# A change to a kernel

A Trainium2 kernel in Tile. Each change is traced through the code before it is run; then its result is given, and at the end why.

## The inputs

From the reference program:

~~~python
kernel_name = 'mk_adj_resnorm_d2_adj_256_4917a7'
_drawn_inputs = setup_inputs
def setup_inputs(seed: int = 0):
    np.random.seed(seed)
    _w = jnp.asarray
    def _rec_inputs():
        import jax
        import jax.numpy as jnp
        _gk = jax.random.key(seed)
        x = -0.0002928 + 1 * jax.random.normal(jax.random.fold_in(_gk, 1), (8, 2048, 256), jnp.float32)
        _a = jax.random.bernoulli(jax.random.fold_in(_gk, 2), 0.00390625, (2048, 2048))
        _a = jnp.logical_or(_a, jnp.swapaxes(_a, -1, -2))
        _a = jnp.logical_or(_a, jnp.eye(2048, dtype=bool))
        adj = _a.astype(jnp.int32)
        return x, adj
    x, adj = _rec_inputs()
    def _L0_gnn_setup():
        import jax, jax.numpy as jnp
        import numpy as np
        ALPHA = 0.2
        NEG_INF = -1000000000000.0
        key = jax.random.key(seed)
        k1, k2, k3, k4, k5 = jax.random.split(key, 5)
        B, N, C_in, C_out = (8, 2048, 256, 256)
        inp = jax.random.normal(k1, (B, N, C_in), dtype=jnp.float32)
        adj = jax.random.randint(k2, (N, N), 0, 2, dtype=jnp.int32)
        limit = 1.414 * np.sqrt(6.0 / (C_in + C_out))
        W1 = jax.random.uniform(k3, (C_in, C_out), jnp.float32, -limit, limit)
        W2 = jax.random.uniform(k4, (C_in, C_out), jnp.float32, -limit, limit)
        W3 = jax.random.uniform(k5, (C_in, C_out), jnp.float32, -limit, limit)
        return {'inp': inp, 'adj': adj, 'W1': W1, 'W2': W2, 'W3': W3}
    _L0_gnn_all = _L0_gnn_setup()
    _L0_gnn_in = {k: v for k, v in _L0_gnn_all.items() if k in ('W1', 'W2', 'W3', )}
    del _L0_gnn_all
    def _L1_gnn_setup():
        import jax, jax.numpy as jnp
        import numpy as np
        IN_DIM = 256
        OUT_DIM = 64
        NUM_HEADS = 4
        ALPHA = 0.2
        NEG_INF = -9000000000000000.0
        key = jax.random.key(seed)
        k1, k2, k3, k4 = jax.random.split(key, 4)
        B, N = (4, 2048)
        h = jax.random.normal(k1, (B, N, IN_DIM), dtype=jnp.float32)
        adj = jax.random.randint(k2, (N, N), 0, 2, dtype=jnp.int32)
        W = jax.random.normal(k3, (IN_DIM, NUM_HEADS * OUT_DIM), dtype=jnp.float32) * (1.0 / np.sqrt(IN_DIM))
        a = jax.random.normal(k4, (2 * OUT_DIM,), dtype=jnp.float32) * (1.0 / np.sqrt(2 * OUT_DIM))
        return {'h': h, 'adj': adj, 'W': W, 'a': a}
    _L1_gnn_all = _L1_gnn_setup()
    _L1_gnn_in = {k: v for k, v in _L1_gnn_all.items() if k in ('W', 'a', )}
    del _L1_gnn_all
    return {
        "x": x,
        "adj": adj,
        "L0_gnn_W1": _L0_gnn_in["W1"],
        "L0_gnn_W2": _L0_gnn_in["W2"],
        "L0_gnn_W3": _L0_gnn_in["W3"],
        "L1_gnn_W": _L1_gnn_in["W"],
        "L1_gnn_a": _L1_gnn_in["a"],
    }
def setup_inputs(seed=0):
    import zlib
    import numpy as np
    out = dict(_drawn_inputs(seed))
    spreads = {}
    factors = {}
    for name, (base, spread) in spreads.items():
        noise = np.random.default_rng([zlib.crc32(name.encode()), seed]).standard_normal(out[name].shape)
        drawn = base * np.exp(spread * noise) if base else spread * noise
        out[name] = jnp.asarray(drawn.astype(out[name].dtype))
    for name, factor in factors.items():
        out[name] = (out[name] * factor).astype(out[name].dtype)
    return out
~~~

## The kernel

This version passes the check below. Parts that the changes do not touch are left out, as marked.

~~~python
import math
# ... lines 2 to 7 stand in the diff
from concourse.bass import ts
from concourse.masks import make_identity
from concourse._compat import with_exitstack
F32 = mybir.dt.float32
BF16 = mybir.dt.bfloat16
I32 = mybir.dt.int32
I16 = mybir.dt.int16
I8 = mybir.dt.int8
AF = mybir.ActivationFunctionType
ALU = mybir.AluOpType
AX = mybir.AxisListType
PSUM = bass.MemoryType.PSUM
AT = bass.IndirectOffsetOnAxis
P = 128
ALPHA = 0.2
EPS = 1e-5
H = 4
D = 64
MASKED = -127.0
DOWN = 2.0**-60
UP = 2.0**60
LOWEST = -3.0e38
SLOTS = (36, 24, 22, 21, 20, 19, 19, 18, 17, 17, 16, 15, 15, 14, 13, 12)
CHUNK = 2
RING = 16
# ... lines 33 to 39 stand in the diff
class Weights:
    def __init__(self, nc, const, tmp, ps_tile, w1, w2, w3, wq, a, C, tag):
        KC = C // P
        self.ident = const.tile([P, P], F32, tag="ident", name=f"{tag}ident")
        make_identity(nc, self.ident)
        self.mhalf = const.tile([P, 1], F32, tag="mhalf", name=f"{tag}mhalf")
        nc.gpsimd.memset(self.mhalf, -0.5)
        self.roots = const.tile([P, 2], F32, tag="roots", name=f"{tag}roots")
        nc.gpsimd.memset(self.roots[:, 0:1], EPS)
        nc.gpsimd.memset(self.roots[:, 1:2], -math.log(2.0) / 3.0)
        self.w3 = const.tile([P, KC, C], F32, tag="w3", name=f"{tag}w3_sb")
        self.sqs = const.tile([P, KC, C + 3 * H], F32, tag="wqs", name=f"{tag}wqs")
        self.wqs = self.sqs[:, :, H:]
        self.A = const.tile([P, KC, C], F32, tag="A", name=f"{tag}A")
        a_bc = const.tile([P, 2 * D], F32, tag="a_bc", name=f"{tag}a_bc")
        w12 = tmp.tile([P, 2, KC, C], F32, tag="t", name=f"{tag}w12")
        for t, src in ((w12[:, 0], w1), (w12[:, 1], w2), (self.w3, w3)):
            nc.scalar.dma_start(t, src.rearrange("(k p) d -> p k d", p=P))
# ... lines 58 to 60 left out
        self.of = nc, tmp, ps_tile, C, tag
    def products(self):
        nc, tmp, ps_tile, C, tag = self.of
        w12, a_bc = self.given
        KC = C // P
        wT = tmp.tile([P, 2, KC, C], F32, tag="t", name=f"{tag}wT")
        for i in range(2):
            pt = ps_tile(f"{tag}ps_w{i}")
            ptv = pt[:, : KC * C].rearrange("p (k d) -> p k d", k=KC)
            for kd in range(KC):
                for kc in range(KC):
                    nc.tensor.transpose(
                        ptv[:, kd, ts(kc, P)], w12[:, i, kc, ts(kd, P)], self.ident
                    )
            nc.vector.tensor_copy(wT[:, i], ptv)
        pa = ps_tile(f"{tag}ps_A")
        for kc in range(KC):
            for kd in range(KC):
                nc.tensor.matmul(
# ... lines 80 to 83 left out
                    stop=(kd == KC - 1),
                )
        nc.vector.tensor_copy(self.A, pa[:, : KC * C].rearrange("p (k d) -> p k d", k=KC))
        for k in range(KC):
            for j in range(2):
                prod = tmp.tile([P, H, D], F32, tag="t", name=f"{tag}wa_{k}_{j}")
                nc.vector.tensor_tensor(
                    prod,
                    self.wqs[:, k, :C].rearrange("p (h d) -> p h d", h=H),
                    a_bc[:, ts(j, D)].unsqueeze(1).to_broadcast([P, H, D]),
                    ALU.mult,
                )
                nc.vector.tensor_reduce(
                    self.wqs[:, k, C + (1 - j) * H : C + (2 - j) * H], prod, AX.X, ALU.add
                )
            nc.vector.tensor_copy(self.sqs[:, k, :H], self.wqs[:, k, C + H :])
    def rows_of(self, nc, const, j, C):
        self.wd = const.tile([P, C // P, P], F32, tag="wd", name="wd")
        nc.gpsimd.memset(self.wd, 0.0)
        for k in range(C // P):
            nc.vector.tensor_copy(
                self.wd[:, k, :].rearrange("p (h r) -> p h r", h=H)[:, :, 0],
                self.wqs[:, k, C + (1 - j) * H : C + (2 - j) * H],
            )
@with_exitstack
def fast_path(
# ... lines 110 to 115 left out
    w3: bass.AP,
# ... lines 117 to 120 left out
):
    nc = tc.nc
    B, N, C = x.shape
    NT = N // P
    KC = C // P
    HB = B // 2
    HC = HB * C
    MOST = 2 + max(SPLIT - 1, SLOTS[0] // 2)
    HG = HB * H
    HW = HC // 2
    CD = C + H
    QW = 2 * CD
    offs = [sum(SLOTS[:t]) for t in range(NT)]
    total = sum(SLOTS)
    const = ctx.enter_context(tc.tile_pool(name="const", bufs=1))
    ring = ctx.enter_context(tc.tile_pool(name="ring", bufs=RING))
    xop = ctx.enter_context(tc.tile_pool(name="xown", bufs=2))
    xrp = ctx.enter_context(tc.tile_pool(name="xres", bufs=3))
    gp = ctx.enter_context(tc.tile_pool(name="g", bufs=2))
    wp = ctx.enter_context(tc.tile_pool(name="wide", bufs=4))
    qp = ctx.enter_context(tc.tile_pool(name="q", bufs=1))
    hsp = ctx.enter_context(tc.tile_pool(name="hs", bufs=1))
    ep = ctx.enter_context(tc.tile_pool(name="e", bufs=3))
    dp = ctx.enter_context(tc.tile_pool(name="diag", bufs=4))
    sp = ctx.enter_context(tc.tile_pool(name="small", bufs=4))
    ps = ctx.enter_context(tc.tile_pool(name="ps", bufs=4, space=PSUM))
    psa = ctx.enter_context(tc.tile_pool(name="psa", bufs=4, space=PSUM))
    def ps_tile(name):
        return ps.tile([P, 512], F32, tag="ps", name=name)
    def acc_tile(name):
        return psa.tile([P, 512], F32, tag="acc", name=name)
    def ring_tile(name):
        return ring.tile([P, CHUNK * 2 * QW], F32, tag="ring", name=name)
    def wide_tile(name):
        return wp.tile([P, 2 * QW], F32, tag="t", name=name)
# ... lines 156 to 169 left out
    x1s = [tc.dram_tile([N, HC], F32, name=f"x1s_{h}") for h in range(2)]
    qg = [tc.dram_tile([N, 2 * QW], F32, name=f"qg_{h}") for h in range(2)]
    own_d = [tc.dram_tile([N, HG], F32, name=f"own_{h}") for h in range(2)]
# ... lines 173 to 177 left out
    ident = w.ident
    twice = const.tile([P, 64], F32, tag="twice", name="twice")
# ... lines 180 to 185 left out
    count = xrp.tile([P, N], I16, tag="xr", name="count")
# ... lines 187 to 196 left out
    junk = hsp.tile([P, N], BF16, tag="hs", name="junk")
# ... lines 198 to 215 left out
    for c in range(NT // 4):
        nc.vector.tensor_tensor(
            spread[:, ts(c, 512)].rearrange("p (t n) -> p t n", t=4),
            ident.unsqueeze(1).to_broadcast([P, 4, P]),
# ... lines 220 to 222 left out
        pk = ps_tile(f"ps_key_{c}")
        nc.tensor.matmul(pk, lhsT=ones, rhs=spread[:, ts(c, 512)], start=True, stop=True)
        nc.scalar.copy(keys[:, ts(c, 512)], pk)
# ... lines 226 to 231 left out
    for it in range(NT):
        if it % 2 == 0:
            nc.vector.tensor_scalar(
                junk1, keys, key[:, it : it + 1], 0.0, ALU.is_gt, ALU.add,
# ... lines 236 to 242 left out
        nc.vector.tensor_scalar(
            rank[:, it : it + 1], sign[:, i : i + 1], 0.5, 0.5 * (N - 1), ALU.mult, ALU.add
# ... lines 245 to 249 left out
    metas = wide_tile("metas")[:NT, : P * 8]
    nc.scalar.dma_start(metas, meta_d.rearrange("(t p) n -> t (p n)", p=P))
    ranked = const.tile([P, 2, NT], F32, tag="ranked", name="ranked")
    for i in range(2):
        pm = ps_tile(f"ps_meta_{i}")[:, :NT]
        nc.tensor.transpose(
            pm, metas.rearrange("t (p n) -> t n p", n=8)[:, i, :], ident[:NT, :NT]
# ... lines 257 to 271 left out
    for r in range(2):
        rr = slice(64 * r, 64 * r + 64)
        pr = ps_tile(f"ps_half_{r}")[:, :NT]
        for c in range(2):
            nc.tensor.matmul(
                pr[64 * c : 64 * c + 64],
                lhsT=ident[rr, rr],
# ... lines 279 to 284 left out
    nc.vector.scalar_tensor_tensor(orderP, orderR, 2.0, half, ALU.mult, ALU.add)
    setup.__exit__(None, None, None)
    ctx.enter_context(tc.manual_schedule(engines={mybir.EngineType.Pool}))
    def checks():
        worst = wide_tile("worst")[:, :P]
# ... lines 290 to 293 left out
        listless = wide_tile("listless")[:, :total]
        nc.vector.tensor_scalar(listless, neg, 0.0, 0.0, ALU.is_lt, ALU.add, accum_out=found)
        nc.vector.tensor_reduce(known, degs, AX.X, ALU.add)
        nc.vector.tensor_tensor(known, known, found, ALU.add)
# ... lines 298 to 300 left out
        pb = ps_tile("ps_bad")
        nc.tensor.transpose(pb[:, :P], worst, ident)
        yield
        most = const.tile([P, 1], F32, tag="most", name="most")
        nc.vector.tensor_reduce(most[0:1, :], pb[0:1, :P], AX.X, ALU.max)
        nc.vector.tensor_copy(flag, most[0:1, :])
        yield
        nc.vector.scalar_tensor_tensor(half, half, 2.0 * N, orderR, ALU.mult, ALU.add)
        for h in range(2):
            for j in range(2):
                nc.vector.tensor_scalar(
                    oidx[:, h, j], half, float((h * HB + j) * N), None, ALU.add
                )
    up = list(range(NT))[::-1]
    def statistics(y, name):
# ... lines 316 to 322 stand in the diff
        _, var = mv
        z = sp.tile([P, HB], F32, tag="z", name=f"z_{name}", bufs=2)
        nc.scalar.activation(z, var, AF.Ln, bias=w.roots[:, 0:1], scale=1.0 / C)
        nc.scalar.activation(z, z, AF.Exp, bias=w.roots[:, 1:2], scale=-0.5)
        return z
    def factors(mv, z, name):
        mean, var = mv
        rstd = sp.tile([P, HB], F32, tag="rstd", name=f"rstd_{name}")
        nc.vector.scalar_tensor_tensor(rstd, z, 1.0 / C, z, ALU.mult, ALU.mult)
        nc.vector.scalar_tensor_tensor(rstd, var, EPS * C, rstd, ALU.add, ALU.mult)
        nc.vector.scalar_tensor_tensor(
            rstd, rstd, 3.0 * 2.0 ** (-2.0 / 3.0), z, ALU.subtract, ALU.mult, reverse0=True
        )
        nmr = sp.tile([P, HB], F32, tag="nmr", name=f"nmr_{name}")
        nc.vector.scalar_tensor_tensor(nmr, mean, -1.0, rstd, ALU.mult, ALU.mult)
        return rstd, nmr
    def normalise(dst, y, b, rstd, nmr):
        nc.scalar.activation(
# ... lines 341 to 374 stand in the diff
            self.K = SLOTS[t]
            self.name = f"{layer}_{h}_{t}"
            n = self.K
            if layer == 0 and n >= SPLIT:
                n = CHUNK * ((n + 2) // (2 * CHUNK))
            elif n > RING * CHUNK * 3 // 4:
                n = -(-n // 2)
            self.parts = [(0, n), (n, self.K - n)][: 1 if n == self.K else 2]
# ... lines 383 to 394 stand in the diff
    def chunk_job(u, i, c):
        k0, K = u.parts[i]
        n = min(CHUNK, K - c * CHUNK)
        r = ring_tile(f"s_{u.name}_{i}_{c}")
        table = (xg, qg)[u.layer][u.h]
        rows = r[:, : CHUNK * table.shape[1]].rearrange("p (s w) -> p s w", s=CHUNK)
        for s in range(n):
            o = offs[u.t] + k0 + c * CHUNK + s
            gather(rows[:, s, :], table[:, :], idx[:, o : o + 1])
        u.chunks[i].append((rows, n, clock[0]))
    def pump():
        while jobs and credits[0] > 0 and jobs[0][0]():
            credits[0] -= 1
            jobs.popleft()[1]()
# ... lines 409 to 417 left out
    def neighbours(t):
        K, o = SLOTS[t], offs[t]
        while t not in loaded:
            yield
        at = clock[0] + 4
        while clock[0] < at:
# ... lines 424 to 428 left out
        some = sp.tile([P, 8 * BLOCKS], F32, tag="some", name=f"some_{t}", bufs=1)
# ... lines 430 to 435 left out
        m = sp.tile([P, 40], F32, tag="m", name=f"m_{t}", bufs=2)
# ... lines 437 to 442 left out
        far = sp.tile([P, 40], F32, tag="far", name=f"far_{t}", bufs=2)[:, :K]
        nc.vector.tensor_scalar(far, m[:, :K], 0.5, FAR, ALU.is_lt, ALU.mult)
        nc.vector.scalar_tensor_tensor(
            idx[:, o : o + K], m[:, :K], 1.0, far, ALU.subtract, ALU.add
        )
        listed[t] = True
    def own_rows(u):
        u.xo = xop.tile([P, HC], F32, tag="xo", name=f"xo_{u.name}")
        gather(u.xo, xg[u.h][:, :], order[:, u.t : u.t + 1])
    def before0(u):
        if u.xo is None:
            own_rows(u)
        xo = u.xo
        u.xr = xrp.tile([P, 2, HW], F32, tag="xr", name=f"xr_{u.name}")
        for r in range(2):
            for c in range(2):
                nc.sync.dma_start(
                    u.xr[64 * c : 64 * c + 64, r, :], xo[64 * r : 64 * r + 64, ts(c, HW)]
                )
# ... lines 462 to 474 stand in the diff
            yield 0
        for i, (k0, K) in enumerate(u.parts):
            n, o = f"{u.name}_{i}", offs[u.t] + k0
            last = i == len(u.parts) - 1
            if i == 0:
                both = ep.tile([P, 2, HB, MOST], F32, tag="e", name=f"e_{n}")
            e = both[:, i, :, : 1 + K + 1]
            for k in range(K):
                c, s = divmod(k, CHUNK)
                while len(u.chunks[i]) <= c:
                    yield 0
                while clock[0] < u.chunks[i][c][2] + 3:
                    yield 0
                rows = u.chunks[i][c][0]
                for b in range(HB):
                    jt = sp.tile([P, C], BF16, tag="j", name=f"j_{n}_{k}_{b}", bufs=4)
                    nc.vector.tensor_tensor_reduce(
                        out=jt,
                        in0=rows[:, s, ts(b, C)],
                        in1=u.g[:, ts(b, C)],
                        scale=1.0,
                        scalar=0.0,
                        op0=ALU.mult,
                        op1=ALU.add,
# ... lines 499 to 503 left out
            nc.vector.tensor_tensor(
                p, p, neg[:, o : o + K].unsqueeze(1).to_broadcast([P, HB, K]), ALU.add
            )
            v = p
            if i:
                v = e[:, :, : 1 + K]
                nc.vector.tensor_copy(e[:, :, 0], u.m[0])
            m = sp.tile([P, HG], F32, tag="m1", name=f"m_{n}")[:, :HB]
            u.m.append(m)
            nc.vector.tensor_reduce(m, v, AX.X, ALU.max)
# ... lines 514 to 521 stand in the diff
        sm = sp.tile([P, HG], F32, tag="s1", name=f"s_{u.name}_{i}")[:, :HB]
        if i:
            v = e[:, :, 1 : 2 + K]
            nc.vector.tensor_tensor(e[:, :, 1 + K], e[:, :, 0], u.s[0], ALU.mult)
        nc.vector.tensor_reduce(sm, v, AX.X, ALU.add)
        if i == len(u.parts) - 1:
            nc.vector.reciprocal(sm, sm)
            v = e[:, :, : 1 + K] if i else p
            nc.vector.tensor_tensor(
# ... lines 531 to 555 stand in the diff
        nc.vector.tensor_tensor(top, u.m[0], u.m[1], ALU.max)
        for i in range(2):
            nc.vector.tensor_tensor(f[:, i, :], u.m[i], top, ALU.subtract)
        nc.scalar.activation(f, f, AF.Exp)
        for i in range(2):
            nc.vector.tensor_tensor(u.s[i], u.s[i], f[:, i, :], ALU.mult)
        nc.vector.tensor_tensor(top, u.s[0], u.s[1], ALU.add)
        nc.vector.reciprocal(top, top)
        nc.vector.tensor_tensor(f, f, top.unsqueeze(1).to_broadcast([P, 2, G]), ALU.mult)
        fs = sp.tile([P, 2, 2, HG // 2], F32, tag="fs", name=f"fs_{u.name}", bufs=1)
        fs = fs[:, :, :, : G // 2]
        for r in range(2):
            rr = slice(64 * r, 64 * r + 64)
            pf = ps_tile(f"ps_f_{u.name}_{r}")[:, :G].rearrange("p (i g) -> p i g", i=2)
            for c in range(2):
                nc.tensor.matmul(
                    pf[64 * c : 64 * c + 64],
                    lhsT=ident[rr, rr],
# ... lines 574 to 578 left out
            nc.vector.tensor_copy(fs[:, :, r, :], pf)
        return fs
    def add_slot(acc, k, K, rows, diag):
        for j in range(1 if diag is None else 2):
            for c in range(2):
                for r in range(2):
                    rr = slice(64 * r, 64 * r + 64)
                    if diag is None:
                        out, lhsT = acc[r][64 * c : 64 * c + 64, :], ident[rr, rr]
                        rhs = rows[rr, ts(c, 2 * CD)].rearrange("p (j w) -> p j w", j=2)[:, :, :C]
                    else:
                        out, lhsT = acc[r][64 * c : 64 * c + 64, ts(j, C)], diag[rr, 2 * c + j, :]
                        rhs = rows[rr, ts(2 * c + j, C)]
                    nc.tensor.matmul(
                        out,
                        lhsT=lhsT,
                        rhs=rhs,
                        start=(k == 0 and j == 0),
# ... lines 597 to 620 stand in the diff
                            nc.scalar.activation(
                                u.hs[:, ts(2 * r + j, C)], u.accs[0][r][:, ts(j, C)], AF.Copy,
                                scale=u.fs[:, r, j : j + 1],
                            )
                yield 1
# ... lines 626 to 698 stand in the diff
        nc.sync.dma_start(u.own, own_d[h][ts(t, P), :])
        u.ready = True
        yield
    def logits1(u):
        while not u.ready:
            yield 0
        for i, (k0, K) in enumerate(u.parts):
            n, o = f"{u.name}_{i}", offs[u.t] + k0
            wide = [P, K, HG]
            so = u.own.rearrange("p (b g) -> p b g", b=HB)
            e = ep.tile(wide, F32, tag="e", name=f"e_{n}")
            for c in range(-(-K // CHUNK)):
                while len(u.chunks[i]) <= c:
                    yield 0
                while clock[0] < u.chunks[i][c][2] + 5:
                    yield 0
                rows, ns, _ = u.chunks[i][c]
                nc.vector.tensor_tensor(
                    e[:, c * CHUNK : c * CHUNK + ns, :].rearrange("p s (b g) -> p s b g", b=HB),
                    rows[:, :ns, :].rearrange("p s (b w) -> p s b w", b=HB)[:, :, :, C:],
                    so.unsqueeze(1).to_broadcast([P, ns, HB, H]),
                    ALU.add,
# ... lines 721 to 724 left out
            nc.vector.tensor_tensor(
                p, p, neg[:, o : o + K].unsqueeze(2).to_broadcast(wide), ALU.add
            )
            yield 0
            m = sp.tile([P, HG], F32, tag="m1", name=f"m1_{n}")
            nc.vector.tensor_reduce(m, p.rearrange("p k c -> p c k"), AX.X, ALU.max)
            nc.vector.tensor_tensor(p, p, m.unsqueeze(1).to_broadcast(wide), ALU.subtract)
            nc.scalar.activation(p, p, AF.Exp)
            yield 0
            yield 0
            pw = ps_tile(f"p_{n}")[:, : K * HG].rearrange("p (k c) -> p k c", k=K)
            sm = sp.tile([P, HG], F32, tag="s1", name=f"s1_{n}")
            nc.vector.tensor_reduce(sm, p.rearrange("p k c -> p c k"), AX.X, ALU.add)
            if len(u.parts) == 1:
# ... lines 739 to 746 left out
            u.m.append(m)
            u.s.append(sm)
            u.p[i], u.ps[i] = pw, p
            yield 0
    def sums1(u):
        u.xr = xrp.tile([P, 2, HW], F32, tag="xr", name=f"xr_{u.name}")
        nc.sync.dma_start(u.xr.rearrange("p r c -> p (r c)"), x1s[u.h][ts(u.t, P), :])
        u.accs = []
        for i, (k0, K) in enumerate(u.parts):
            while u.p[i] is None:
                yield 0
            acc = [acc_tile(f"acc_{u.name}_{i}_{r}") for r in range(2)]
            chunks = -(-K // CHUNK)
            def weighted(c):
                rows, n, _ = u.chunks[i][c]
                v = rows[:, :n, :].rearrange("p s (b w) -> p (s b) w", b=HB)
# ... lines 763 to 765 left out
                pv = pv.rearrange("p k (b g) -> p (k b) g", b=HB)
                if c % SHARE == SHARE - 1:
                    for a in range(n * HB):
                        for g in range(H):
                            nc.scalar.activation(
                                v[:, a, g, :], v[:, a, g, :], AF.Copy, scale=pv[:, a, g : g + 1]
                            )
                else:
                    nc.vector.tensor_tensor(
                        v, v, pv.unsqueeze(3).to_broadcast([P, n * HB, H, D]), ALU.mult
                    )
            for c in range(chunks):
# ... lines 778 to 781 left out
                rows, n, _ = u.chunks[i][c]
                for s in range(n):
                    add_slot(acc, c * CHUNK + s, K, rows[:, s, :], None)
# ... lines 785 to 787 left out
            u.accs.append(acc)
    def after1(u):
        h, t, n = u.h, u.t, u.name
        v = u.accs[0]
        if len(u.accs) == 2:
            fs = shares(u, HG)
            v = wide_tile(f"v_{n}")[:, :HC]
            v = [v[:, ts(r, HW)] for r in range(2)]
            v2 = wide_tile(f"v2_{n}")[:, :HC]
            for r in range(2):
                for i, d in ((0, v[r]), (1, v2[:, ts(r, HW)])):
                    nc.vector.tensor_tensor(
                        d.rearrange("p (a d) -> p a d", d=D),
                        u.accs[i][r].rearrange("p (a d) -> p a d", d=D),
                        fs[:, i, r, :].unsqueeze(2).to_broadcast([P, HG // 2, D]),
                        ALU.mult,
                    )
                nc.vector.tensor_tensor(v[r], v[r], v2[:, ts(r, HW)], ALU.add)
            yield
        ex = wide_tile(f"ex_{n}")[:, :HC]
        for r in range(2):
            nc.scalar.activation(ex[:, ts(r, HW)], v[r], AF.Exp)
        nc.scalar.activation(ex, ex, AF.Relu, bias=ones[:, 0:1], scale=-1.0)
        yield
        yield
        y = u.xr.rearrange("p r c -> p (r c)")
        nc.vector.tensor_tensor(y, y, ex, ALU.subtract)
        yield
        for r in range(2):
            nc.vector.scalar_tensor_tensor(
                u.xr[:, r, :], v[r], 0.0, u.xr[:, r, :], ALU.max, ALU.add
            )
        yield
        yb = y.rearrange("p (b c) -> p b c", b=HB)
        mv = yield from statistics(yb, n)
        def store(o):
# ... lines 824 to 831 left out
        rstd, nmr = factors(mv, root(mv, n), n)
        o = wide_tile(f"o_{n}")[:, :HC].rearrange("p (b c) -> p b c", b=HB)
        yield
        for b in range(HB):
            normalise(o, yb, b, rstd, nmr)
            if b % 2 == 1:
                yield
        late.append((clock[0] + LATE, lambda: store(o)))
    units = [Unit(0, h, t) for h in range(2) for t in up]
    mixed = up[:8] + up[15:] + up[8:15]
    units += [Unit(1, 0, t) for t in mixed] + [Unit(1, 1, t) for t in mixed[::-1]]
    for j, u in enumerate(units):
        if j == 0:
            for t in up[:3]:
                jobs.append((lambda: True, lambda t=t: list_job(t)))
        elif j + 2 < NT:
            t = up[j + 2]
            jobs.append((lambda: True, lambda t=t: list_job(t)))
        for i, (k0, K) in enumerate(u.parts):
            for c in range(-(-K // CHUNK)):
                jobs.append(
                    (
                        lambda u=u: listed[u.t] and (u.layer == 0 or tabled[0] >= NT * (u.h + 1)),
                        lambda u=u, i=i, c=c: chunk_job(u, i, c),
                    )
                )
    for j, u in enumerate(units):
        u.index = j
# ... lines 860 to 882 stand in the diff
        for queue in queues:
            for _ in range(min(len(queue), 2)):
                if queue and next(queue[0], queue) is queue:
# ... lines 886 to 892 stand in the diff
        lists.append(neighbours(t))
    for u in units[:3]:
        starts.append(before[u.layer](u))
    for j, u in enumerate(units):
        begun = False
        if 0 < j and j + 2 < NT:
            lists.append(neighbours(up[j + 2]))
        if j == NT:
            ends.append(checks())
        if j == 2 * NT:
            ordered.__exit__(None, None, None)
# ... lines 904 to 910 stand in the diff
            nc.gpsimd.dma_start(xg[1][n, ts(b, C)], x[HB + b, n])
        if j + 3 < 2 * NT:
            own_rows(units[j + 3])
# ... lines 914 to 919 stand in the diff
            if not begun and left <= u.K / 2 and j + 3 < len(units):
# ... lines 921 to 928 stand in the diff
    ctx: ExitStack,
    tc: tile.TileContext,
    x: bass.AP,
    adj: bass.AP,
    w1: bass.AP,
    w2: bass.AP,
    w3: bass.AP,
    wq: bass.AP,
    a: bass.AP,
    out: bass.AP,
):
    nc = tc.nc
    B, N, C = x.shape
    NT = N // P
    KC = C // P
    NCH = N // 512
    const = ctx.enter_context(tc.tile_pool(name="gconst", bufs=1))
    maskp = ctx.enter_context(tc.tile_pool(name="gmask", bufs=1))
    xp = ctx.enter_context(tc.tile_pool(name="gxrow", bufs=NT))
    widep = ctx.enter_context(tc.tile_pool(name="gwide", bufs=2 * H))
# ... lines 949 to 952 left out
    sp = ctx.enter_context(tc.tile_pool(name="gsmall", bufs=8))
    ps = ctx.enter_context(tc.tile_pool(name="gps", bufs=3, space=PSUM))
    psa = ctx.enter_context(tc.tile_pool(name="gpsa", bufs=2, space=PSUM))
    def ps_tile(name):
        return ps.tile([P, 1024], F32, tag="ps", name=name)
    def wide_tile(name):
        return widep.tile([P, N], F32, tag="wide", name=name)
    w = Weights(nc, const, tp, ps_tile, w1, w2, w3, wq, a, C, "g")
    w.products()
    w.rows_of(nc, const, 1, C)
    ident = w.ident
# ... lines 964 to 968 left out
    def batch(b):
        xrows = []
        for it in range(NT):
            t = xp.tile([P, C], F32, tag="x", name=f"gx_{it}")
            nc.sync.dma_start(t, x[b, ts(it, P), :])
            xrows.append(t)
        def transpose_rows(dst, name):
            for g in range(NT // 4):
                pt = ps_tile(f"gps_x_{name}_{g}").rearrange("p (k n) -> p k n", k=KC)
                for j in range(4):
                    for k in range(KC):
                        nc.tensor.transpose(
                            pt[:, k, ts(j, P)], xrows[4 * g + j][:, ts(k, P)], ident
                        )
                nc.vector.tensor_copy(dst[0][:, ts(g, 512)], pt[:, 0, :])
                nc.scalar.copy(dst[1][:, ts(g, 512)], pt[:, 1, :])
        def transpose_p(t, name):
            pT = ptp.tile([P, NT, P], F32, tag="pT", name=f"gpT_{name}")
            for half in range(2):
                pt = ps_tile(f"gps_t_{name}_{half}").rearrange("p (j n) -> p j n", n=P)
                for j in range(8):
                    nc.tensor.transpose(pt[:, j, :], t[:, ts(half * 8 + j, P)], ident)
                nc.scalar.copy(pT[:, ts(half, 8), :], pt)
            return pT
        def masked_max(t, it, name):
            mx = sp.tile([P, 1], F32, tag="mx", name=f"gmx_{name}")
            nc.vector.tensor_tensor_reduce(
# ... lines 996 to 998 left out
                scale=UP,
                scalar=LOWEST,
                op0=ALU.add,
# ... lines 1002 to 1004 left out
            nm = sp.tile([P, 1], F32, tag="nm", name=f"gnm_{name}")
            nc.vector.tensor_scalar_mul(nm, mx, -1.0)
            return nm
        def layernorm(y, dst, name):
            st = sp.tile([P, nc.vector.BN_STATS_DIM], F32, tag="st", name=f"gst_{name}")
            nc.vector.bn_stats(st, y)
            mv = sp.tile([P, nc.vector.BN_AGGR_DIM], F32, tag="mv", name=f"gmv_{name}")
            nc.vector.bn_aggr(mv, st)
            rstd = sp.tile([P, 1], F32, tag="rstd", name=f"grstd_{name}")
            nc.gpsimd.tensor_scalar_add(rstd, mv[:, 1:2], EPS)
            nc.gpsimd.tensor_tensor(rstd, rstd, w.mhalf, ALU.pow)
            nc.vector.tensor_scalar(dst, y, mv[:, 0:1], rstd, ALU.subtract, ALU.mult)
        xT = [wide_tile(f"gxT_{k}") for k in range(KC)]
        transpose_rows(xT, "0")
        gT = [wide_tile(f"ggT_{k}") for k in range(KC)]
        for k2 in range(KC):
            for c2 in range(NCH // 2):
                pg = ps_tile(f"gps_g_{k2}_{c2}")
                for j in range(2):
                    for k in range(KC):
                        nc.tensor.matmul(
                            pg[:, ts(j, 512)],
                            lhsT=w.A[:, k, ts(k2, P)],
                            rhs=xT[k][:, ts(2 * c2 + j, 512)],
                            start=(k == 0),
                            stop=(k == KC - 1),
                        )
                nc.scalar.copy(gT[k2][:, ts(c2, 1024)], pg)
        h3 = valp.tile([P, NT, C], F32, tag="val", name="gh3")
        for g in range(NT // 4):
            ph = ps_tile(f"gps_h_{g}").rearrange("p (j d) -> p j d", d=C)
# ... lines 1036 to 1045 left out
        for it in range(NT):
# ... lines 1047 to 1064 left out
            acc = psa.tile([P, 512], F32, tag="acc", name=f"gacc0_{it}")[:, :C]
            for j in range(NT):
                nc.tensor.matmul(
                    acc, lhsT=pT[:, j, :], rhs=h3[:, j, :], start=(j == 0), stop=(j == NT - 1)
# ... lines 1069 to 1076 left out
        xT = [wide_tile(f"gx1T_{k}") for k in range(KC)]
# ... lines 1078 to 1093 left out
        for g in range(NT // 2):
            pq = ps_tile(f"gps_q_{g}").rearrange("p (j d) -> p j d", j=2)
# ... lines 1096 to 1114 left out
        for it in range(NT):
            sm = sp.tile([P, H], F32, tag="sm1", name=f"gsm1_{it}")
            acc = psa.tile([P, 512], F32, tag="acc", name=f"gacc1_{it}")[:, :C]
# ... lines 1118 to 1175 left out
def kernel(**inputs):
# ... lines 1177 to 1182 left out
    arrays, args = {}, []
    for name in _INS:
        v = _np.ascontiguousarray(inputs[name])
        arrays[f"in_{name}_dram"] = v
        args.append(
            nc.dram_tensor(
# ... lines 1189 to 1192 left out
    args.append(nc.dram_tensor("out_0_dram", shape, F32, kind="ExternalOutput").ap())
# ... lines 1194 to 1197 left out
~~~

## The check

Each version is built for the chip and then run in the instruction-level simulator with its race detector on. The run must end, and the outputs must be finite and agree with the reference within bounds. A version can fail by a data race, a semaphore race, a deadlock, NaN or inf, wrong values, a read of memory that it has not written, or a refusal by the build. The simulator fills memory that was never written with NaN and refuses most reads of bytes that still belong to an earlier tile. Tile gives a tile its slot at its first write; tiles of one tag take their slots in the order in which the code first writes them, while other ready work may be reordered; a deadlock over slots is found when the kernel is built. The race detector takes semaphore waits and drains, with what follows from them, as order. Queue order serves between TensorE's matmuls and transposes, except in the row-tile case below; on another engine it does not order a compute instruction's write after an earlier compute instruction's read, whatever the distance. It also counts as data races, when nothing orders them, two engines on one PSUM bank and 32-partition quadrant, reads included; two matmuls from different row tiles of one tiling mode into one bank and quadrant; and two Pool instructions in which different Q7 cores both read or both write the same 16 partitions, the cores being counted from each operand's start partition. A wait on an engine's compute instruction covers its earlier compute instructions. Most reads of SBUF or PSUM bytes last written under another tensor's name are refused, padding included.

## Change 1, to the kernel above

~~~diff
--- before.py
+++ after.py
@@ -2,6 +2,7 @@
 from collections import deque
 from contextlib import ExitStack
 from functools import partial
+from heapq import heappop, heappush
 import concourse.bass as bass
 import concourse.tile as tile
 from concourse import mybir
@@ -33,7 +34,8 @@
 SPLIT = 16
 LEAD = 5
 LATE = 6
-SLACK = 8
+SLACK = 9
+AHEAD = 2
 BLOCKS = 24
 SHARE = 5
 FAR = float(2**16)
@@ -316,7 +318,7 @@
         st = sp.tile([P, 2, nc.vector.BN_STATS_DIM], F32, tag="st", name=f"st_{name}")
         for i in range(2):
             nc.vector.bn_stats(st[:, i, :], y[:, 2 * i : 2 * i + 2, :].rearrange("p b c -> p c b"))
-        yield
+            yield
         mv = st.rearrange("p i (b s) -> p (i b) s", s=3)
         return mv[:, :, 1], mv[:, :, 2]
     def root(mv, name):
@@ -341,34 +343,26 @@
             dst[:, b, :], y[:, b, :], AF.Identity,
             bias=nmr[:, b : b + 1], scale=rstd[:, b : b + 1],
         )
-    def transposed(src, name, dst):
-        pts = []
-        for i in range(2):
-            pts.append(ps_tile(f"ps_t_{name}_{i}"))
-            for j in range(4):
-                nc.tensor.transpose(pts[i][:, ts(j, P)], src[:, ts(4 * i + j, P)], ident)
-        yield
-        for i in range(2):
-            nc.scalar.copy(dst[:, ts(i, 512)], pts[i])
-        yield
-    def projected(srcT, weight, name, evict, gap=2):
-        pps = []
-        for i in range(2):
-            pps.append(ps_tile(f"ps_p_{name}_{i}"))
-            for j in range(2):
-                for k in range(KC):
-                    nc.tensor.matmul(
-                        pps[i][:, ts(j, C)],
-                        lhsT=srcT[:, ts((2 * i + j) * KC + k, P)],
-                        rhs=weight[:, k, :],
-                        start=(k == 0),
-                        stop=(k == KC - 1),
-                    )
-        for _ in range(gap):
-            yield
-        for i in range(2):
-            evict(i, pps[i])
-        yield
+    def due(distance, stage, *args):
+        heappush(events, (clock[0] + distance, len(stamps), partial(stage, *args)))
+        stamps.append(None)
+    def turn(src, name, i, dst):
+        pt = ps_tile(f"ps_t_{name}_{i}")
+        for j in range(4):
+            nc.tensor.transpose(pt[:, ts(j, P)], src[:, ts(4 * i + j, P)], ident)
+        due(2, nc.scalar.copy, dst[:, ts(i, 512)], pt)
+    def project(srcT, weight, name, i, distance, evict):
+        pp = ps_tile(f"ps_p_{name}_{i}")
+        for j in range(2):
+            for k in range(KC):
+                nc.tensor.matmul(
+                    pp[:, ts(j, C)],
+                    lhsT=srcT[:, ts((2 * i + j) * KC + k, P)],
+                    rhs=weight[:, k, :],
+                    start=(k == 0),
+                    stop=(k == KC - 1),
+                )
+        due(distance, evict, i, pp)
     class Unit:
         def __init__(self, layer, h, t):
             self.layer, self.h, self.t = layer, h, t
@@ -383,12 +377,12 @@
             self.chunks = [[] for _ in self.parts]
             self.p = [None] * len(self.parts)
             self.ps = [None] * len(self.parts)
-            self.m, self.s = [], []
+            self.m, self.s, self.diags = [], [], []
             self.xo = None
             self.ready = False
     scored, tabled = [0], [0]
     late = deque()
-    tails = deque()
+    events, stamps = [], []
     clock = [0]
     credits = [RING]
     jobs = deque()
@@ -462,13 +456,23 @@
         for _ in range(4):
             yield
         xT = wide_tile(f"xT_{u.name}")
-        yield from transposed(xo, f"x_{u.name}", xT)
+        for i in range(2):
+            turn(xo, f"x_{u.name}", i, xT)
+            yield
+        for _ in range(3):
+            yield
         while scored[0] < u.index - 1:
             yield
         u.g = gp.tile([P, HC], F32, tag="g", name=f"g_{u.name}")
-        yield from projected(
-            xT, w.A, f"g_{u.name}", lambda i, pp: nc.scalar.copy(u.g[:, ts(i, 512)], pp)
-        )
+        for i in range(2):
+            project(
+                xT, w.A, f"g_{u.name}", i, 2,
+                lambda i, pp: nc.scalar.copy(u.g[:, ts(i, 512)], pp),
+            )
+            yield
+        yield
+        yield
+        yield
         u.ready = True
     def logits0(u):
         while not u.ready:
@@ -514,8 +518,8 @@
             nc.vector.tensor_tensor(
                 v, v, m.unsqueeze(2).to_broadcast([P, HB, v.shape[2]]), ALU.subtract
             )
-            tails.append((clock[0] + 1, partial(nc.scalar.activation, v, v, AF.Exp)))
-            tails.append((clock[0] + 4, partial(weights0, u, i, K, e, m)))
+            due(2, nc.scalar.activation, v, v, AF.Exp)
+            due(4, weights0, u, i, K, e, m)
             yield 0
     def weights0(u, i, K, e, m):
         p = v = e[:, :, 1 : 1 + K]
@@ -531,25 +535,25 @@
                 v, v, sm.unsqueeze(2).to_broadcast([P, HB, v.shape[2]]), ALU.mult
             )
             if i:
-                u.fs = spread_shares(u, e)
+                due(2, spread_shares, u, e)
         u.s.append(sm)
         u.p[i] = p
     def spread_shares(u, e):
         fs = sp.tile([P, 2, 2], F32, tag="f0", name=f"f0_{u.name}", bufs=2)
+        pf = ps_tile(f"ps_f0_{u.name}")[:, :4].rearrange("p (r j) -> p r j", r=2)
         for r in range(2):
             rr = slice(64 * r, 64 * r + 64)
-            pf = ps_tile(f"ps_f0_{u.name}_{r}")[:, :2]
             for c in range(2):
                 nc.tensor.matmul(
-                    pf[64 * c : 64 * c + 64],
+                    pf[64 * c : 64 * c + 64, r, :],
                     lhsT=ident[rr, rr],
                     rhs=e[rr, ts(c, 2), 0],
                     start=True,
                     stop=True,
                     tile_position=(64 * r, 64 * c),
                 )
-            nc.scalar.copy(fs[:, r, :], pf)
-        return fs
+        due(2, nc.scalar.copy, fs, pf)
+        u.fs = fs
     def shares(u, G):
         f = sp.tile([P, 2, HG], F32, tag="f", name=f"f_{u.name}", bufs=1)[:, :, :G]
         top = sp.tile([P, HG], F32, tag="top", name=f"top_{u.name}", bufs=1)[:, :G]
@@ -597,24 +601,34 @@
                         stop=(k == K - 1 and (j == 1 or diag is None)),
                         tile_position=(64 * r, 64 * c),
                     )
+    def diagonals():
+        for u in units[: 2 * NT]:
+            for i, (k0, K) in enumerate(u.parts):
+                while u.p[i] is None:
+                    yield 0
+                for k in range(K):
+                    diag = dp.tile([P, HB, 64], F32, tag="dg", name=f"dg_{u.name}_{i}_{k}")
+                    for b in range(HB):
+                        nc.scalar.activation(
+                            diag[:, b, :], twice, AF.Copy, scale=u.p[i][:, b, k : k + 1]
+                        )
+                    u.diags.append(diag)
+                    yield 1
     def sums0(u):
         u.accs = []
         for i, (k0, K) in enumerate(u.parts):
-            while u.p[i] is None:
-                yield 0
-            acc = [acc_tile(f"acc_{u.name}_{i}_{r}") for r in range(2)]
+            acc = None
             for k in range(K):
+                while len(u.diags) <= k0 + k:
+                    yield 0
+                if acc is None:
+                    acc = [acc_tile(f"acc_{u.name}_{i}_{r}") for r in range(2)]
                 c, s = divmod(k, CHUNK)
                 rows, n, _ = u.chunks[i][c]
-                diag = dp.tile([P, HB, 64], F32, tag="dg", name=f"dg_{u.name}_{i}_{k}")
-                for b in range(HB):
-                    nc.scalar.activation(
-                        diag[:, b, :], twice, AF.Copy, scale=u.p[i][:, b, k : k + 1]
-                    )
-                add_slot(acc, k, K, rows[:, s, :], diag)
+                add_slot(acc, k, K, rows[:, s, :], u.diags[k0 + k])
                 if s == n - 1:
                     credits[0] += 1
-                if i == 1 and k == 3:
+                if i == 1 and k == 4:
                     u.hs = hsp.tile([P, HC], F32, tag="hs", name=f"hs_{u.name}")
                     for r in range(2):
                         for j in range(2):
@@ -626,73 +640,97 @@
             u.accs.append(acc)
     def after0(u):
         h, t, n = u.h, u.t, u.name
-        yield
-        if len(u.parts) == 2:
-            yield
-            yield
-            for r in range(2):
-                v = u.hs[:, ts(r, HW)]
-                nc.vector.tensor_tensor(v, v, u.accs[1][r], ALU.add)
-        else:
-            u.hs = hsp.tile([P, HC], F32, tag="hs", name=f"hs_{u.name}")
-            for r in range(2):
-                nc.scalar.copy(u.hs[:, ts(r, HW)], u.accs[0][r])
-        yield
-        hs = u.hs
-        hT = wide_tile(f"hT_{n}")
-        yield from transposed(hs, f"h_{n}", hT)
-        y = wide_tile(f"y0_{n}")[:, :HC]
+        def whole():
+            if len(u.parts) == 2:
+                for r in range(2):
+                    v = u.hs[:, ts(r, HW)]
+                    nc.vector.tensor_tensor(v, v, u.accs[1][r], ALU.add)
+            else:
+                u.hs = hsp.tile([P, HC], F32, tag="hs", name=f"hs_{u.name}")
+                for r in range(2):
+                    nc.scalar.copy(u.hs[:, ts(r, HW)], u.accs[0][r])
+        def turn_h(i):
+            if i == 0:
+                u.hT = wide_tile(f"hT_{n}")
+            turn(u.hs, f"h_{n}", i, u.hT)
+        def project_h(i):
+            if i == 0:
+                u.y = wide_tile(f"y0_{n}")[:, :HC]
+                u.yb = u.y.rearrange("p (b c) -> p b c", b=HB)
+                u.st = sp.tile([P, 2, nc.vector.BN_STATS_DIM], F32, tag="st", name=f"st_{n}")
+            project(u.hT, w.w3, f"h_{n}", i, 3, residual)
         def residual(i, pp):
             nc.vector.scalar_tensor_tensor(
-                y[:, ts(i, 512)], pp, 0.0, u.xr[:, i, :], ALU.max, ALU.add
-            )
-        yield from projected(hT, w.w3, f"h_{n}", residual, 4)
-        yb = y.rearrange("p (b c) -> p b c", b=HB)
-        mv = yield from statistics(yb, n)
-        z = root(mv, n)
-        yield
-        yield
-        rstd, nmr = factors(mv, z, n)
-        for b in range(HB):
-            normalise(yb, yb, b, rstd, nmr)
-        yield
-        nc.sync.dma_start(x1s[h][ts(t, P), :], y)
-        x1T = wide_tile(f"x1T_{n}")
-        yield
-        yield from transposed(y, f"x1_{n}", x1T)
-        qrow = qp.tile([P, 2, QW + 2 * H], F32, tag="q", name=f"q_{n}")
-        for r in range(2):
-            pqs = []
+                u.y[:, ts(i, 512)], pp, 0.0, u.xr[:, i, :], ALU.max, ALU.add
+            )
+            nc.vector.bn_stats(
+                u.st[:, i, :], u.yb[:, 2 * i : 2 * i + 2, :].rearrange("p b c -> p c b")
+            )
+            if i == 1:
+                mv = u.st.rearrange("p i (b s) -> p (i b) s", s=3)
+                u.mv = mv[:, :, 1], mv[:, :, 2]
+                due(2, roots)
+        def roots():
+            u.z = root(u.mv, n)
+            due(2, scales)
+        def scales():
+            u.scales = factors(u.mv, u.z, n)
+            due(2, norms, 0)
+            due(3, norms, 2)
+        def norms(b0):
+            for b in (b0, b0 + 1):
+                normalise(u.yb, u.yb, b, *u.scales)
+            if b0:
+                nc.sync.dma_start(x1s[h][ts(t, P), :], u.y)
+                due(2, turn_x, 0)
+                due(3, turn_x, 1)
+        def turn_x(i):
+            if i == 0:
+                u.x1T = wide_tile(f"x1T_{n}")
+            turn(u.y, f"x1_{n}", i, u.x1T)
+            due(4, queries, i)
+        def queries(r):
+            if r == 0:
+                u.qrow = qp.tile([P, 2, QW + 2 * H], F32, tag="q", name=f"q_{n}")
             for j in range(2):
                 i = 2 * r + j
-                pqs.append(ps_tile(f"ps_q_{n}_{i}"))
+                pq = ps_tile(f"ps_q_{n}_{i}")
                 for k in range(KC):
                     nc.tensor.matmul(
-                        pqs[j][:, : C + 2 * H],
-                        lhsT=x1T[:, ts(i * KC + k, P)],
+                        pq[:, : C + 2 * H],
+                        lhsT=u.x1T[:, ts(i * KC + k, P)],
                         rhs=w.sqs[:, k, j * H : j * H + CD + H],
                         start=(k == 0),
                         stop=(k == KC - 1),
                     )
-            yield
-            for j in range(2):
-                nc.scalar.copy(qrow[:, r, ts(j, CD + H)], pqs[j][:, : CD + H])
-        for c in range(2):
-            for j in range(2):
-                nc.sync.dma_start(
-                    own_d[h][ts(t, P), ts(2 * c + j, H)].rearrange("(r p) g -> p r g", r=2),
-                    qrow[64 * c : 64 * c + 64, :, j * (QW + H) : j * (QW + H) + H],
-                )
+                due(
+                    2, nc.scalar.copy, u.qrow[:, r, ts(j, CD + H)], pq[:, : CD + H]
+                )
+            if r == 1:
+                due(3, own_terms)
+        def own_terms():
+            for c in range(2):
+                for j in range(2):
+                    nc.sync.dma_start(
+                        own_d[h][ts(t, P), ts(2 * c + j, H)].rearrange("(r p) g -> p r g", r=2),
+                        u.qrow[64 * c : 64 * c + 64, :, j * (QW + H) : j * (QW + H) + H],
+                    )
+            late.append((clock[0] + 4, store))
         def store():
             for r in range(2):
                 scatter(
                     f"q{h}",
                     qg[h].rearrange("n (q c) -> (n q) c", q=2),
                     orderP[:, t, r : r + 1],
-                    qrow[:, r, H : H + QW],
+                    u.qrow[:, r, H : H + QW],
                 )
             tabled[0] += 1
-        late.append((clock[0] + 8, store))
+        split = len(u.parts) == 2
+        at = 4 if split else 2
+        due(at, whole)
+        for i in range(2):
+            due(at + 2 + i, turn_h, i)
+            due(at + 7 + i, project_h, i)
     def before1(u):
         h, t = u.h, u.t
         u.own = sp.tile([P, HG], F32, tag="own", name=f"own_{u.name}")
@@ -860,23 +898,23 @@
     before = (before0, before1)
     logits = (logits0, logits1)
     sums = (sums0, sums1)
-    after = (after0, after1)
     ahead = [0.0]
     def all_logits():
         for u in units:
             yield from logits[u.layer](u)
             scored[0] += 1
-    def finish(u):
-        yield from after[u.layer](u)
     stream = all_logits()
+    drawing, drawn = diagonals(), [0]
     queues = [deque() for _ in range(3)]
     starts, ends, lists = queues
     def tick(limit):
         pump()
         while late and late[0][0] <= clock[0]:
             late.popleft()[1]()
-        while tails and tails[0][0] <= clock[0]:
-            tails.popleft()[1]()
+        while events and events[0][0] <= clock[0]:
+            heappop(events)[2]()
+        if drawn[0] < AHEAD:
+            drawn[0] += next(drawing, 0)
         for _ in range(2):
             if ahead[0] < limit:
                 ahead[0] += next(stream, 0)
@@ -886,7 +924,7 @@
                     queue.popleft()
         clock[0] += 1
     ordered = tc.manual_schedule(
-        engines={mybir.EngineType.DVE, mybir.EngineType.PE}
+        engines={mybir.EngineType.DVE, mybir.EngineType.Activation, mybir.EngineType.PE}
     )
     ordered.__enter__()
     for t in up[:3]:
@@ -904,7 +942,7 @@
         ends_of = [u.K - k0 - K for k0, K in u.parts]
         follow = [K for _, K in u.parts[1:]] + [units[min(j + 1, len(units) - 1)].parts[0][1]]
         while len(ends) > 1:
-            tick(u.parts[0][1] + SLACK if u.layer == 0 else 0)
+            tick(0)
         if 2 <= j < 10:
             b, i = divmod(j - 2, 2)
             n = ts(i, N // 2)
@@ -914,6 +952,7 @@
         left = float(u.K)
         for share in sums[u.layer](u):
             ahead[0] -= share
+            drawn[0] -= share if u.layer == 0 else 0
             left -= share
             i = next(i for i, end in enumerate(ends_of) if left > end or end == 0)
             tick(follow[i] + (SLACK if u.layer == 0 else left - ends_of[i] + LEAD))
@@ -921,8 +960,11 @@
                 begun = True
                 v = units[j + 3]
                 starts.append(before[v.layer](v))
-        ends.append(finish(u))
-    while any(queues) or late:
+        if u.layer == 0:
+            after0(u)
+        else:
+            ends.append(after1(u))
+    while any(queues) or late or events:
         tick(0)
 @with_exitstack
 def general_path(
~~~

### Trace

1. Hunks in order.
- Import of `heappop`, `heappush`; `SLACK` 8 to 9; new `AHEAD = 2`.
- `statistics`: `yield` moves inside the loop, tag "st".
- `transposed`/`projected` become `due`, `turn`, `project`: one "ps" tile per call, eviction deferred through a heap.
- `Unit` gains `diags`; `tails` becomes `events, stamps`.
- `before0`: uses `turn`/`project`; tags "t", "g", "ps".
- `logits0`: Exp at +2, `weights0` at +4.
- `weights0`: `spread_shares` deferred by 2.
- `spread_shares`: one PSUM tile `pf` shaped [P, 2, 2] replaces two tiles; one deferred copy into `fs`.
- `diagonals` generator takes the "dg" tiles out of `sums0`; `hs` copy moves from k == 3 to k == 4.
- `after0` becomes a chain of events; tags "hs", "t", "st", "q", "ps".
- `tick` drains `events`, advances `drawing`; Activation joins `manual_schedule`; `tick(0)` while `len(ends) > 1`; the final loop also waits for `events`.

2. Does the changed `spread_shares` code run? In `Unit`, layer 0 splits when `n >= SPLIT` = 16. SLOTS[0..10] = 36, 24, 22, 21, 20, 19, 19, 18, 17, 17, 16 split; 15, 15, 14, 13, 12 do not. `up` runs t = 15 down to 0, so units 0 to 4 are whole and unit 5 (t = 10, K = 16) is the first split: n = 2 * (18 // 4) = 8, parts [(0, 8), (8, 8)]. For i = 1, `weights0` enters `if i == len(u.parts) - 1:` and `if i: due(2, spread_shares, u, e)`. It runs for 11 units per half, 22 in all.

3. Which banks do the four matmuls write? Before: `pf = ps_tile(f"ps_f0_{u.name}_{r}")[:, :2]` stood inside `for r in range(2)`, so each r had its own [P, 512] fp32 tile, 2 KiB per partition, a full bank. After: `pf = ps_tile(f"ps_f0_{u.name}")[:, :4].rearrange("p (r j) -> p r j", r=2)` stands outside the loop. The trips:
- r=0, c=0: `tile_position=(0, 0)`, partitions 0-63, columns 0-1.
- r=0, c=1: (0, 64), partitions 64-127, columns 0-1.
- r=1, c=0: (64, 0), partitions 0-63, columns 2-3.
- r=1, c=1: (64, 64), partitions 64-127, columns 2-3.
All four have `lhsT=ident[rr, rr]`, 64 by 64, so one tiling mode. Trips 1 and 3 come from row tiles 0 and 64 and write the same bank, quadrants 0 and 1. Trips 2 and 4 do the same in quadrants 2 and 3.

4. Does anything order trip 1 against trip 3? Both are TensorE instructions issued one after the other with only trip 2 between them. Their inputs `ident` and `e[rr, ts(c, 2), 0]` are complete before trip 1: the last write of `e[:, :, 0]` is the `tensor_tensor(v, v, sm..., ALU.mult)` over `e[:, :, : 1 + K]`, covering all partitions in one instruction. The old `nc.scalar.copy(fs[:, r, :], pf)` inside the loop is gone; the copy is now `due(2, nc.scalar.copy, fs, pf)`, after all four. Tile gives these two TensorE instructions queue order only, and the check does not accept queue order across row tiles of one tiling mode that write one bank and quadrant. The Trainium skill, page "PSUM — Partial Sum Buffer", states that different row tiles cannot access one bank at the same time, that software must synchronise them, and that with outputs of one or two fp32 columns the measured result was silently wrong sums. Disjoint columns do not help, since the unit is bank and quadrant. This is a data race on every schedule.

5. Do the written-bits add a value fault there? Each matmul has `start=True, stop=True`. Trip 3 clears the bits of the bank on quadrants 0-1 but leaves the data in columns 0-1, and nothing accumulates afterwards. The copy reads columns 0-3 on all 128 partitions, all written. In serial execution the values are right, so the race is the only fault at this place.

6. Other row-tiled matmuls. `add_slot` writes `acc[r]`, and `acc = [acc_tile(...) for r in range(2)]` still gives one bank per row tile. `shares` keeps `ps_tile(f"ps_f_{u.name}_{r}")` inside its r loop. `turn` and `project` use full 128-row operands into one fresh tile each, where queue order serves. `project` opens group j=1 only after group j=0 has had `stop=(k == KC - 1)`, so the second `start` clears no open group.

7. Is `u.fs` set and filled before `sums0` uses it at `i == 1 and k == 4`? Let `weights0` for part 1 run in tick T. It sets `u.p[1]`, and `spread_shares` runs at T+2, its copy at T+4. In `tick`, events come before `next(drawing, 0)`, so diag k=0 can be drawn at T. `sums0` resumes after that tick: k=0 after T, k=1 after T+1, up to k=4 after T+4, one tick per `yield 1`. The copy event at T+4 has run by then. The smallest second part is 8 slots, so k = 4 exists. Closed by the move from 3 to 4, with no tick to spare.

8. `before0` trace order. `turn` 0 at a, `turn` 1 at a+1, copies at a+2 and a+3; three more yields put `project` 0 at a+5 at the earliest. `project` 0 at b, 1 at b+1, copies into `u.g` at b+2, b+3; `u.ready = True` at b+5. A queue may advance its head twice in one tick when `len(queue)` is 2 or more: `range(min(len(queue), 2))`. Then turns fall at a, a, copies at a+2, and `project` 0 after five yields falls at a+2, in the queue phase, after that tick's events. `u.ready` likewise lands at or after the tick of the last copy. Writes precede reads in both paces.

9. `after0` chain, with at = 2 or 4. `whole` at `at`; `turn_h` at at+2, at+3; copies into `hT` at at+4, at+5; `project_h` at at+7, at+8; `residual` at at+10, at+11, writing `u.y` and `u.st`; `roots` at+13; `scales` at+15; `norms` at+17, at+18; `turn_x` at+20, at+21; copies at+22, at+23; `queries` at+24, at+25; `qrow` copies at+26, at+27; `own_terms` at+28; `store` from at+32. Each reader follows its writer. `queries(r)` reads `x1T` columns 512r to 512r+511, which `turn_x(r)` filled.

10. Slot pressure under fixed order on three engines. Tag "dg": `drawn[0] < AHEAD` holds at most about 2 unconsumed tiles against 4 slots. Tag "q", 1 slot: live from at+26 to at+32, and units are at least 12 ticks apart. Tag "hs", 1 slot: readers `turn_h` at +6, +7 after the unit ends; the next split unit writes `hs` at k0 + 4 >= 12 ticks. Tag "t", 4 slots: `y` lives from at+10 to at+21, with `hT`, `x1T` and one `xT` beside it; for 12-tick units that is about 4. Tag "ps": the tiles of `turn`, `project`, `queries` and `spread_shares` live 2 to 3 ticks; `queries` takes 2 per tick for two ticks, reaching 4, and a fifth from `turn` or `project` waits on a copy. Whether such a wait closes a cycle depends on tick alignment set partly in lines left out, so a build deadlock stays possible and unshown.

11. Weighing. The slot deadlock of step 10 would come first, at build, but it is only possible. The row-tile writes into one bank in steps 3 and 4 are certain and first met at unit 5 (layer 0, h = 0, t = 10). The forecast is a data race, a PSUM bank conflict on `ps_f0_0_0_10`.

Verdict before the run: it fails with a data race (chance of passing: 4 in 100).

### Result

The version failed with a data race.

~~~text
PsumBankConflict: PSUM bank conflict (core 0): PE WRITE(ps_f0_0_0_10_3481) and the earlier PE WRITE(ps_f0_0_0_10_3481) both use PSUM bank 1, partitions 0-31, and nothing orders them: the earlier instruction is PE instruction #871 and engine PE is only synchronized with PE instructions through #834. PSUM collision: two Tensor Engine matmuls from different row tiles (stationary operands at SBUF partitions 0 and 64, tiling mode 64x64) write the same PSUM bank quadrant (partitions 0-63 and 0-63) without ordering. The PE array runs different row tiles of one tiling mode concurrently; on trn2 this is NRT error 1004 (PSUM_COLLISION) at 4 or more fp32 columns per matmul and silently wrong sums at 1-2 columns.
Prior Instruction I-3482 :  PE Matmult wait:S[DVE_49]>=724 out=[dt.float32@ps_f0_0_0_10_3481_set:[[512, 64], [1, 2]]] in=[dt.float32@e_0_0_10_0_2551_set+80:[[160, 64], [20, 2]], dt.float32@ident_113_set:[[128, 64], [1, 64]]] start_tensor_calc=True stop_tensor_calc=True tile_size=(64, 64) tile_position=(0, 0) 
Current Instruction I-3484 :  PE Matmult out=[dt.float32@ps_f0_0_0_10_3481_set+2:[[512, 64], [1, 2]]] in=[dt.float32@e_0_0_10_0_2551_set+10320:[[160, 64], [20, 2]], dt.float32@ident_113_set+8256:[[128, 64], [1, 64]]] start_tensor_calc=True stop_tensor_calc=True tile_size=(64, 64) tile_position=(64, 0) 
~~~

## Trying a fix

Steps 3 and 4 found this. I-3482 has tile_position (0, 0), I-3484 has (64, 0). Both write ps_f0_0_0_10_3481 in bank 1, quadrants included, with PE synchronized only through #834. Each r needs its own PSUM tile, as in `shares`; the deferral can stay.

~~~diff
--- before.py
+++ after.py
@@ -541,10 +541,10 @@
     def spread_shares(u, e):
         fs = sp.tile([P, 2, 2], F32, tag="f0", name=f"f0_{u.name}", bufs=2)
-        pf = ps_tile(f"ps_f0_{u.name}")[:, :4].rearrange("p (r j) -> p r j", r=2)
         for r in range(2):
             rr = slice(64 * r, 64 * r + 64)
+            pf = ps_tile(f"ps_f0_{u.name}_{r}")[:, :2]
             for c in range(2):
                 nc.tensor.matmul(
-                    pf[64 * c : 64 * c + 64, r, :],
+                    pf[64 * c : 64 * c + 64],
                     lhsT=ident[rr, rr],
                     rhs=e[rr, ts(c, 2), 0],
@@ -553,5 +553,5 @@
                     tile_position=(64 * r, 64 * c),
                 )
-        due(2, nc.scalar.copy, fs, pf)
+            due(2, nc.scalar.copy, fs[:, r, :], pf)
         u.fs = fs
     def shares(u, G):
~~~

Two live tiles never share a bank, so row tiles 0 and 64 no longer meet. Both copies fall at T+4, before the use of `u.fs` at k == 4. The pair adds one "ps" tile for two ticks, against 4 slots. A wait there should clear, since each copy trails its matmuls by two ticks and depends on nothing issued later. A slot deadlock, or a later fault that this one hid, remains the risk. Chance of passing: 77 in 100.

The patched version passed the check.

The pass confirms that one bank per row tile ends the conflict and that the extra "ps" tile brings no deadlock at build; the patched version was not run on a chip. This is a cure: the copying stays deferred, now as one copy per `r`, and no wait is added. It gives up the single merged tile and its single copy. `add_slot`, `shares` and the setup loop with `ps_half_{r}` already keep a tile per `r`, so no other printed place needs mending.

## Why change 1 failed

The deciding rule is in the message and in the Trainium skill, page "PSUM — Partial Sum Buffer": different row tiles may not access one bank at the same time, and software must synchronise them. Before the change, one [P, 512] fp32 tile, a whole bank, per r protected these lines.

On a chip (not run) there would be harm too: the message and that page both give silently wrong sums for outputs of 1-2 columns, and these have 2.

The trace in hindsight. The cause was the right one; steps 3 and 4 decided it.

Step 10's deadlock doubt rested in part on left-out lines. The patched version settles it for this schedule: it built and ran with the same event chain and with two "ps" tiles in `spread_shares`.

To carry over. When a change merges small PSUM tiles into one, list the `tile_position` of every matmul that writes the merged tile. Different row positions of one tiling mode onto the same 32-partition quadrant need separate banks, or a semaphore wait or drain between them, even with disjoint columns.
